# A change to a kernel

A Trainium2 kernel in raw Bass. Each change is traced through the code before it is run; then its result is given, and at the end why.

## The inputs

From the reference program:

~~~python
kernel_name = 'mk_xattn_seq_d1_seqx_r2_d3dc25'
_drawn_inputs = setup_inputs
def setup_inputs(seed: int=0):
    np.random.seed(seed)
    _w = jnp.asarray
    def _rec_inputs():
        import jax
        import jax.numpy as jnp
        _rk = jax.random.key(seed)
        x = -0.0003929 + 0.9999 * jax.random.normal(jax.random.fold_in(_rk, 1), (8, 512, 1024), jnp.float32)
        _lenS = 512 - jax.random.randint(jax.random.fold_in(_rk, 7), (8,), 0, max(1, 512 // 4) + 1, jnp.int32)
        _lenS2 = 512 - jax.random.randint(jax.random.fold_in(_rk, 8), (8,), 0, max(1, 512 // 4) + 1, jnp.int32)
        _ctx_2048P = jax.random.normal(jax.random.fold_in(_rk, 11), (8, 16, 1024), jnp.float32)
        _ctx_2048c = jax.random.dirichlet(jax.random.fold_in(_rk, 511), 0.3 * jnp.ones((16,), jnp.float32), (8, 512))
        _ctx_2048t = jnp.einsum('bsk,bkd->bsd', _ctx_2048c, _ctx_2048P)
        _ctx_2048t = _ctx_2048t * jax.lax.rsqrt(jnp.mean(jnp.square(_ctx_2048t)) + 1e-12) * 0.953939
        ctx_2048 = 2.81802e-05 + 1.00001 * (_ctx_2048t + 0.3 * jax.random.normal(jax.random.fold_in(_rk, 611), (8, 512, 1024), jnp.float32))
        return (x, ctx_2048)
    x, ctx_2048 = _rec_inputs()
    def _L0_xattn_setup():
        import jax, jax.numpy as jnp
        import numpy as np
        B, C1, C2, N = (8, 512, 512, 1024)
        D = C2 // 8
        key = jax.random.key(seed)
        ks = jax.random.split(key, 8)
        s1 = 1.0 / np.sqrt(C1)
        s2 = 1.0 / np.sqrt(C2)
        return {'x1': jax.random.normal(ks[0], (B, C1, N), jnp.float32), 'x2': jax.random.normal(ks[1], (B, C2, N), jnp.float32), 'Wq': jax.random.uniform(ks[2], (D, C1), jnp.float32, -s1, s1), 'bq': jax.random.uniform(ks[3], (D,), jnp.float32, -s1, s1), 'Wk': jax.random.uniform(ks[4], (D, C2), jnp.float32, -s2, s2), 'bk': jax.random.uniform(ks[5], (D,), jnp.float32, -s2, s2), 'Wv': jax.random.uniform(ks[6], (C1, C2), jnp.float32, -s2, s2), 'bv': jax.random.uniform(ks[7], (C1,), jnp.float32, -s2, s2)}
    _L0_xattn_all = _L0_xattn_setup()
    _L0_xattn_in = {k: v for k, v in _L0_xattn_all.items() if k in ('Wq', 'bq', 'Wk', 'bk', 'Wv', 'bv')}
    del _L0_xattn_all
    return {'x': x, 'ctx_2048': ctx_2048, 'L0_xattn_Wq': _L0_xattn_in['Wq'], 'L0_xattn_bq': _L0_xattn_in['bq'], 'L0_xattn_Wk': _L0_xattn_in['Wk'], 'L0_xattn_bk': _L0_xattn_in['bk'], 'L0_xattn_Wv': _L0_xattn_in['Wv'], 'L0_xattn_bv': _L0_xattn_in['bv']}
def setup_inputs(seed=0):
    import zlib
    import numpy as np
    out = dict(_drawn_inputs(seed))
    spreads = {}
    factors = {'L0_xattn_bq': 2.746, 'L0_xattn_bk': 8.0}
    for name, (base, spread) in spreads.items():
        noise = np.random.default_rng([zlib.crc32(name.encode()), seed]).standard_normal(out[name].shape)
        drawn = base * np.exp(spread * noise) if base else spread * noise
        out[name] = jnp.asarray(drawn.astype(out[name].dtype))
    for name, factor in factors.items():
        out[name] = (out[name] * factor).astype(out[name].dtype)
    return out
~~~

## The kernel

This version passes the check below. Parts that the changes do not touch are left out, as marked.

~~~python
from contextlib import ExitStack
import concourse.bass as bass
from concourse import mybir
F32 = mybir.dt.float32
F32R = mybir.dt.float32r
ACT = mybir.ActivationFunctionType
ALU = mybir.AluOpType
AX_X = mybir.AxisListType.X
B, C, N, D = 8, 512, 1024, 64
P = 128
KT = C // P
CT = C // P
MT = N // P
HALVES = 2
NH = N // HALVES
NT = NH // P
ST = HALVES * NT
OG = HALVES * CT
ACC = MT + OG
BANKS = 4
OUTS = 4
Q = 32
NQ = P // Q
PAIRS = MT // 2
DVE_PAIRS = PAIRS // 2 + PAIRS
MOVED = NQ * NQ * 16
V_BANK0 = (0, 1, 2, 3, 0, 1, 0, 1)
T_BANK0 = (2, 2, 2, 0)
def build(nc, x1_d, x2_d, wq_d, bq_d, wk_d, bk_d, wv_d, bv_d, out_d):
    with ExitStack() as ctx:
        def sb(name, shape, dt):
            return ctx.enter_context(nc.sbuf_tensor(name, shape, dt))
        def psum(name, shape):
            return ctx.enter_context(nc.psum_tensor(name, shape, F32))
        def sem(name):
            return ctx.enter_context(nc.semaphore(name))
        stage1 = sb("stage1", [P, KT, N], F32)
        stage2 = sb("stage2", [P, KT, N], F32)
        xs_hi = sb("xs_hi", [P, KT, N], F32R)
        xs_lo = sb("xs_lo", [P, KT, N], F32R)
        vt_hi = sb("vt_hi", [P, MT, C], F32R)
        vt_lo = sb("vt_lo", [P, MT, C], F32R)
        probs = sb("probs", [P, 2, N], F32)
# ... lines 44 to 48 left out
        k_hh = sb("k_hh", [P, N], F32R)
        k_ll = sb("k_ll", [P, N], F32R)
        cross = sb("cross", [D, N], F32)
        full = sb("full", [D, N], F32)
# ... lines 53 to 63 left out
        inv = sb("inv", [P, ST], F32)
# ... lines 65 to 67 left out
        probs0 = blocks[:].rearrange("p a t r -> p (a t r)").rearrange("p (t n) -> p t n", t=NT)
        x0_hi = pt_hi[:].rearrange("p (k a) n -> p k (a n)", k=KT)
        x0_lo = pt_lo[:].rearrange("p (k a) n -> p k (a n)", k=KT)
        acc_ps = psum("acc_ps", [P, BANKS, NH])
        s_ps = psum("s_ps", [P, 2, 2, NH])
# ... lines 73 to 99 left out
        s_x1hi = sem("s_x1hi")
        s_x1lo_e = sem("s_x1lo_e")
        s_x1lo_o = sem("s_x1lo_o")
        s_x2hi = sem("s_x2hi")
# ... lines 104 to 110 left out
        s_ksum = sem("s_ksum")
        s_qhi = sem("s_qhi")
        s_qlo = sem("s_qlo")
        s_khi = sem("s_khi")
        s_klo = sem("s_klo")
# ... lines 116 to 118 left out
        s_inv = sem("s_inv")
        s_norm = sem("s_norm")
        s_blk = sem("s_blk")
        s_phi = sem("s_phi")
        s_plo = sem("s_plo")
        s_plo_odd = sem("s_plo_odd")
        s_used = sem("s_used")
        s_v = sem("s_v")
        s_vhi = sem("s_vhi")
        s_o = sem("s_o")
        s_acc = sem("s_acc")
        block = ctx.enter_context(nc.Block())
        def turned(t):
            return acc_ps[:, T_BANK0[t]:T_BANK0[t] + 2, :].rearrange("p a (m r) -> p (a m) r", r=Q)
        def pt_tile(pt, t):
            return pt.rearrange("p m (i t r) -> p t (m i) r", i=NQ, t=NT)[:, t, :, :]
        def half_of(b, h):
            return b * HALVES + h
        @block.sync
        def _(sp):
            def load_x1(b, k):
                sp.dma_start(stage1[:, k, :], x1_d[b, k * P:(k + 1) * P, :]).then_inc(s_in1[k], 16)
            def load_x2(b, k):
                sp.dma_start(stage2[:, k, :], x2_d[b, k * P:(k + 1) * P, :]).then_inc(s_in2[k], 16)
            def residual(b, h, c):
                sp.dma_start(o_sb[:, c, :],
                             x1_d[b, c * P:(c + 1) * P, h * NH:(h + 1) * NH]).then_inc(s_res[c], 16)
            def next_residual(b, h, c):
                sp.wait_ge(s_out[c], half_of(b, h) * 16)
                residual(b, h, c)
            def store(b, h, c):
                sp.wait_ge(s_acc, b * ACC + BANKS + MT + h * CT + c + 1)
                sp.dma_start(out_d[b, c * P:(c + 1) * P, h * NH:(h + 1) * NH],
                             o_sb[:, c, :]).then_inc(s_out[c], 16)
            def move(b, h):
                sp.wait_ge(s_blk, half_of(b, h) * NT + NT)
                for i in range(NQ):
                    src = blocks[i * Q:(i + 1) * Q, :, :, :].rearrange("p (m j) t r -> p j m (t r)", j=NQ)
                    for j in range(NQ):
                        sp.dma_start(pt_raw[j * Q:(j + 1) * Q, :, i * P:(i + 1) * P],
                                     src[:, j, :, :]).then_inc(s_moved, 16)
            def next_x1(b, k):
                sp.wait_ge((s_x1lo_e, s_x1lo_o)[k % 2], b * 2 - 2 + k // 2 + 1)
                load_x1(b, k)
            def next_x2(b, k):
                sp.wait_ge((s_x2lo_e, s_x2lo_o)[k % 2], b * 2 - 2 + k // 2 + 1)
                load_x2(b, k)
            def batch(b, last):
                nb = b + 1
                if not last:
                    for k in range(KT):
                        next_x1(nb, k)
                    for k in (0, 2, 1, 3):
                        next_x2(nb, k)
                move(b, 1)
                store(b, 0, 0)
                store(b, 0, 1)
                next_residual(b, 1, 0)
                for c in (2, 3):
                    store(b, 0, c)
                    next_residual(b, 1, c - 1)
                store(b, 1, 0)
                next_residual(b, 1, 3)
                for c in range(1, CT):
                    store(b, 1, c)
                    if not last:
                        next_residual(nb, 0, c - 1)
                if not last:
                    move(nb, 0)
                    next_residual(nb, 0, CT - 1)
            def weight(k):
                sp.dma_start(wv_raw[:, k, :], wv_d[k * P:(k + 1) * P, :]).then_inc(s_wv[k], 16)
# ... lines 191 to 213 left out
        def _(pool):
            def low(out, src, hi):
                return nc.gpsimd.tensor_tensor(out, src, hi.bitcast(F32), ALU.subtract)
            nc.gpsimd.memset(ident[:], 0.0).then_inc(s_zero, 1)
            pool.wait_ge(s_zero, 1)
            nc.gpsimd.affine_select(out=ident[:], in_=ident[:], compare_op=ALU.not_equal, fill=1.0, base=0,
                                    pattern=[[-1, P]], channel_multiplier=1).then_inc(s_ident, 1)
            pool.wait_ge(s_wqhi, 1)
            low(wq_s[:, :, D:2 * D], wq_raw, wq_s[:, :, 0:D]).then_inc(s_wqlo, 1)
            for k in (0, 2):
                pool.wait_ge(s_x1hi, k + 1)
                low(x0_lo[:, k, :], stage1[:, k, :], x0_hi[:, k, :]).then_inc(s_x1lo_e, 1)
            def first_normalise(p, t):
                pool.wait_ge(s_inv, t + 1)
                nc.gpsimd.tensor_scalar(p, p, inv[:, t:t + 1], None, ALU.mult).then_inc(s_norm, 1)
            for t in range(NT):
                first_normalise(probs0[:, t, :], t)
            for t in (4, 5):
                first_normalise(probs[:, t % 2, :], t)
            def p_lo(b, j):
                pool.wait_ge(s_phi, half_of(b, 0) * PAIRS + j + 1)
                low(pt_lo[:, 2 * j:2 * j + 2, :], pt_raw[:, 2 * j:2 * j + 2, :],
                    pt_hi[:, 2 * j:2 * j + 2, :]).then_inc(s_plo_odd, 1)
            with pool.Fori(0, B - 1) as b:
                for k in (0, 2):
                    pool.wait_ge(s_x1hi, b * KT + KT + k + 1)
                    low(xs_lo[:, k, :], stage1[:, k, :], xs_hi[:, k, :]).then_inc(s_x1lo_e, 1)
                for i, k in enumerate((0, 2)):
                    pool.wait_ge(s_x2hi, b * KT + KT + i + 1)
                    low(xs_lo[:, k, :], stage2[:, k, :], xs_hi[:, k, :]).then_inc(s_x2lo_e, 1)
                p_lo(b + 1, 1)
                p_lo(b + 1, 3)
        @block.scalar
        def _(act):
            def copy(out, in_):
                return nc.scalar.activation(out, in_, ACT.Copy)
            def round_x1(b, k):
                act.wait_ge(s_in1[k], b * 16 + 16)
                copy(xs_hi[:, k, :], stage1[:, k, :]).then_inc(s_x1hi, 1)
            def round_x2(b, k):
                act.wait_ge(s_in2[k], b * 16 + 16)
                copy(xs_hi[:, k, :], stage2[:, k, :]).then_inc(s_x2hi, 1)
            def cross_rows(slot):
                return copy(cross[:], s_ps[D:2 * D, slot, :, :].rearrange("p a n -> p (a n)"))
            def q_cross(b):
                act.wait_ge(s_q, b + 1)
                cross_rows(0).then_inc(s_qcross, 1)
            def first_q_cross():
                act.wait_ge(s_ksum, 1)
                act.wait_ge(s_qa, 1)
                copy(cross[:, 0:NH], s_ps[D:2 * D, 1, 0, :]).then_inc(s_qcross_a, 1)
                act.wait_ge(s_q, 1)
                copy(cross[:, NH:N], s_ps[D:2 * D, 1, 1, :]).then_inc(s_qcross, 1)
            def first_q_high_a():
                act.wait_ge(s_qsum_a, 1)
                copy(q_st[0:D, 0:NH], full[:, 0:NH]).then_inc(s_qhi_a, 1)
            def first_q_high_b():
                act.wait_ge(s_qsum, 1)
                copy(q_st[0:D, NH:N], full[:, NH:N]).then_inc(s_qhi, 1)
            def first_k_cross():
                act.wait_ge(s_k, 1)
                cross_rows(0).then_inc(s_kcross, 1)
            def q_high(b):
                act.wait_ge(s_qsum, b + 1)
                copy(q_st[0:D, :], full[:]).then_inc(s_qhi, 1)
            def k_cross(b):
                act.wait_ge(s_k, b + 1)
                cross_rows(1).then_inc(s_kcross, 1)
            def k_high(b):
                act.wait_ge(s_ksum, b + 1)
                for half in range(2):
                    copy(k_hh[half * D:(half + 1) * D, :], full[:]).then_inc(s_khi, 1)
            def first_exp(t):
                act.wait_ge(s_max, t + 1)
                nc.scalar.activation(probs0[:, t, :], s_ps[:, t % 2, :, :].rearrange("p a n -> p (a n)"),
                                     ACT.Exp, bias=negmax[:, t:t + 1],
                                     accum_out=rowsum[:, t:t + 1]).then_inc(s_exp, 1)
            def first_normalise(t):
                act.wait_ge(s_inv, t + 1)
                nc.scalar.activation(probs[:, t % 2, :], probs[:, t % 2, :], ACT.Copy,
                                     scale=inv[:, t:t + 1]).then_inc(s_norm, 1)
            def exp(b, t):
                act.wait_ge(s_max, b * ST + t + 1)
                act.wait_ge(s_blk, b * ST + t - 1)
                nc.scalar.activation(probs[:, t % 2, :], s_ps[:, t % 2, :, :].rearrange("p a n -> p (a n)"),
                                     ACT.Exp, bias=negmax[:, t:t + 1],
                                     accum_out=rowsum[:, t:t + 1]).then_inc(s_exp, 1)
            def first_v_hi(m):
                act.wait_ge(s_v, m + 1)
                copy(vt_hi[:, m, :], acc_ps[:, V_BANK0[m], :]).then_inc(s_vhi, 1)
            def v_hi(b, m):
                act.wait_ge(s_v, b * MT + m + 1)
                copy(vt_hi[:, m, :], acc_ps[:, m % BANKS, :]).then_inc(s_vhi, 1)
            def p_hi(b, h, j):
                if j == 0:
                    act.wait_ge(s_moved, half_of(b, h) * MOVED)
                if j < PAIRS - 1:
                    act.wait_ge(s_used, half_of(b, h) * (PAIRS - 1) - (PAIRS - 1) + j + 1)
                else:
                    act.wait_ge(s_o, half_of(b, h) * CT)
                copy(pt_hi[:, 2 * j:2 * j + 2, :], pt_raw[:, 2 * j:2 * j + 2, :]).then_inc(s_phi, 1)
            def v_phase(b):
                v_hi(b, 1)
# ... lines 317 to 323 left out
                p_hi(b, 0, 2)
                p_hi(b, 0, 3)
                v_hi(b, 5)
                exp(b, 6)
                v_hi(b, 6)
                v_hi(b, 7)
            def batch(b, last, first=False):
                nb = b + 1
                if first:
                    round_x1(nb, 0)
                    round_x1(nb, 1)
                    exp(b, 6)
                    round_x1(nb, 2)
                    first_normalise(6)
                    exp(b, 7)
                    round_x1(nb, 3)
                    first_normalise(7)
                else:
                    if not last:
                        round_x1(nb, 0)
                        round_x1(nb, 1)
                    exp(b, 7)
                    if not last:
                        round_x1(nb, 2)
                        round_x1(nb, 3)
                if not last:
                    q_cross(nb)
                    round_x2(nb, 0)
                    q_high(nb)
                    round_x2(nb, 2)
                    round_x2(nb, 1)
                    round_x2(nb, 3)
                for j in range(PAIRS):
                    p_hi(b, 1, j)
                if last:
                    return
                k_cross(nb)
                k_high(nb)
                for t in range(NT):
                    exp(nb, t)
                v_hi(nb, 0)
                v_phase(nb)
            def first_p_hi(t):
                act.wait_ge(s_blk, t + 1)
                copy(pt_tile(pt_hi, t), turned(t)).then_inc(s_phi, 1)
            def first_x2_hi(k):
                act.wait_ge(s_in2[k], 16)
                cols = slice(NH if k == 0 else 0, N)
                copy(xs_hi[:, k, cols], stage2[:, k, cols]).then_inc(s_x2hi, 1)
            def weight_hi(k):
                act.wait_ge(s_wv[k], 16)
                copy(wv_hi[:, k, :], wv_raw[:, k, :]).then_inc(s_wvhi, 1)
            def first_x1_hi(k):
                act.wait_ge(s_in1[k], 16)
                copy(x0_hi[:, k, :], stage1[:, k, :]).then_inc(s_x1hi, 1)
            act.wait_ge(s_head, 16)
            copy(xs_hi[:, 0, 0:NH], stage2[:, 0, 0:NH]).then_inc(s_headhi, 1)
            weight_hi(0)
            act.wait_ge(s_wk, 16)
            copy(wk_s[:, :, 0:D], wk_raw).then_inc(s_wkhi, 1)
            first_x2_hi(0)
            for k in range(1, KT):
                first_x2_hi(k)
                weight_hi(k)
            first_x1_hi(0)
            act.wait_ge(s_wq, 16)
            copy(wq_s[:, :, 0:D], wq_raw).then_inc(s_wqhi, 1)
            first_x1_hi(1)
            first_k_cross()
            first_x1_hi(2)
            first_v_hi(0)
            first_x1_hi(3)
            first_v_hi(1)
            k_high(0)
            first_q_cross()
            first_v_hi(2)
            first_q_high_a()
            first_v_hi(3)
            first_q_high_b()
            first_v_hi(4)
            first_exp(0)
            first_exp(1)
            first_v_hi(5)
            first_p_hi(0)
            first_exp(2)
            first_exp(3)
            first_v_hi(6)
            first_p_hi(1)
            first_v_hi(7)
            first_p_hi(2)
            first_p_hi(3)
            exp(0, 4)
            exp(0, 5)
            batch(0, False, first=True)
            with act.Fori(1, B - 1) as b:
                batch(b, False)
            batch(B - 1, True)
        @block.vector
        def _(dve):
            def sub(out, a, hi):
                return nc.vector.tensor_tensor(out, a, hi.bitcast(F32), ALU.subtract)
            def join(bias, slot):
                return nc.vector.scalar_tensor_tensor(
                    out=full[:], in0=s_ps[0:D, slot, :, :].rearrange("p a n -> p (a n)"), scalar=bias[:, 0:1],
                    in1=cross[:], op0=ALU.add, op1=ALU.add)
            def q_sum(b):
                dve.wait_ge(s_qcross, b + 1)
                join(bias_q, 0).then_inc(s_qsum, 1)
            def first_q_sum():
                dve.wait_ge(s_bqv, 2 * 16)
                dve.wait_ge(s_klo, 2)
                dve.wait_ge(s_qcross_a, 1)
                nc.vector.scalar_tensor_tensor(
                    out=full[:, 0:NH], in0=s_ps[0:D, 1, 0, :], scalar=bias_q[:, 0:1], in1=cross[:, 0:NH],
                    op0=ALU.add, op1=ALU.add).then_inc(s_qsum_a, 1)
                dve.wait_ge(s_qcross, 1)
                nc.vector.scalar_tensor_tensor(
                    out=full[:, NH:N], in0=s_ps[0:D, 1, 1, :], scalar=bias_q[:, 0:1], in1=cross[:, NH:N],
                    op0=ALU.add, op1=ALU.add).then_inc(s_qsum, 1)
            def first_q_low_a():
                dve.wait_ge(s_qhi_a, 1)
                sub(q_st[D:2 * D, 0:NH], full[:, 0:NH], q_st[0:D, 0:NH]).then_inc(s_qlo_a, 1)
            def first_q_low_b():
                dve.wait_ge(s_qhi, 1)
                sub(q_st[D:2 * D, NH:N], full[:, NH:N], q_st[0:D, NH:N]).then_inc(s_qlo, 1)
            def first_k_sum():
                dve.wait_ge(s_bk, 16)
                dve.wait_ge(s_kcross, 1)
                join(bias_k, 0).then_inc(s_ksum, 1)
            def q_low(b):
                dve.wait_ge(s_qhi, b + 1)
                sub(q_st[D:2 * D, :], full[:], q_st[0:D, :]).then_inc(s_qlo, 1)
            def k_sum(b):
                dve.wait_ge(s_kcross, b + 1)
                join(bias_k, 1).then_inc(s_ksum, 1)
            def k_low(b):
                for half in range(2):
                    dve.wait_ge(s_khi, b * 2 + half + 1)
                    sub(k_ll[half * D:(half + 1) * D, :], full[:], k_hh[0:D, :]).then_inc(s_klo, 1)
            def low_x1(b, k):
                dve.wait_ge(s_x1hi, b * KT + k + 1)
                sub(xs_lo[:, k, :], stage1[:, k, :], xs_hi[:, k, :]).then_inc(s_x1lo_o, 1)
            def low_x2(b, k):
                dve.wait_ge(s_x2hi, b * KT + (1 if k == 0 else 4 if k == 3 else 3))
                sub(xs_lo[:, k, :], stage2[:, k, :], xs_hi[:, k, :]).then_inc((s_x2lo_e, s_x2lo_o)[k % 2], 1)
            def neg_max(b, t):
                dve.wait_ge(s_s, b * ST + t + 1)
                nc.vector.tensor_reduce(negmax[:, t:t + 1], s_ps[:, t % 2, :, :].rearrange("p a n -> p (a n)"),
                                        AX_X, ALU.max, negate=True).then_inc(s_max, 1)
            def inverse(t):
                dve.wait_ge(s_exp, t + 1)
                nc.vector.reciprocal(inv[:, t:t + 1], rowsum[:, t:t + 1]).then_inc(s_inv, 1)
            def normalise(b, t):
                dve.wait_ge(s_exp, b * ST + t + 1)
                nc.vector.reciprocal(inv[:, t:t + 1], rowsum[:, t:t + 1]).then_inc(s_inv, 1)
                dve.wait_ge(s_inv, b * ST + t + 1)
                nc.vector.tensor_scalar(probs[:, t % 2, :], probs[:, t % 2, :], inv[:, t:t + 1], None,
                                        ALU.mult).then_inc(s_norm, 1)
            def turn(b, t, first=False):
                h, i = t // NT, t % NT
                if i == 0 and not first:
                    dve.wait_ge(s_moved, half_of(b, h) * MOVED - MOVED)
                dve.wait_ge(s_norm, b * ST + t + 1)
                nc.vector.transpose(blocks[:, :, i, :],
                                    probs[:, t % 2, :].rearrange("p (j r) -> p j r", r=Q)).then_inc(s_blk, 1)
            def first_v_lo(m):
                dve.wait_ge(s_vhi, m + 1)
                sub(vt_lo[:, m, :], acc_ps[:, V_BANK0[m], :], vt_hi[:, m, :]).then_inc(s_acc, 1)
            def v_lo(b, m):
                dve.wait_ge(s_vhi, b * MT + m + 1)
                sub(vt_lo[:, m, :], acc_ps[:, m % BANKS, :], vt_hi[:, m, :]).then_inc(s_acc, 1)
            def p_lo(b, h, j):
                dve.wait_ge(s_phi, half_of(b, h) * PAIRS + j + 1)
                sub(pt_lo[:, 2 * j:2 * j + 2, :], pt_raw[:, 2 * j:2 * j + 2, :],
                    pt_hi[:, 2 * j:2 * j + 2, :]).then_inc(s_plo, 1)
            def out(b, h, c):
                dve.wait_ge(s_o, b * OG + h * CT + c + 1)
                dve.wait_ge(s_res[c], half_of(b, h) * 16 + 16)
                nc.vector.scalar_tensor_tensor(
                    out=o_sb[:, c, :], in0=acc_ps[:, c % BANKS, :], scalar=bias_v[:, c:c + 1],
                    in1=o_sb[:, c, :], op0=ALU.add, op1=ALU.add).then_inc(s_acc, 1)
            def v_phase(b):
                v_lo(b, 1)
# ... lines 507 to 516 left out
                p_lo(b, 0, 2)
                turn(b, 5)
                v_lo(b, 5)
                normalise(b, 6)
                v_lo(b, 6)
                neg_max(b, 7)
                turn(b, 6)
                v_lo(b, 7)
                normalise(b, 7)
            def batch(b, last):
                nb = b + 1
                dve.wait_ge(s_plo_odd, b * 2 + 2)
                turn(b, 7)
                if not last:
                    low_x1(nb, 1)
                    low_x1(nb, 3)
                out(b, 0, 0)
                out(b, 0, 1)
                if not last:
                    dve.wait_ge(s_klo, nb * 2)
                    q_sum(nb)
                    q_low(nb)
                    low_x2(nb, 1)
                for j in range(PAIRS):
                    p_lo(b, 1, j)
                if not last:
                    low_x2(nb, 3)
                out(b, 0, 2)
                out(b, 0, 3)
                out(b, 1, 0)
                if not last:
                    dve.wait_ge(s_qlo, nb + 1)
                    k_sum(nb)
                    k_low(nb)
                out(b, 1, 1)
                if last:
                    out(b, 1, 2)
                    out(b, 1, 3)
                    return
                neg_max(nb, 0)
                normalise(nb, 0)
                neg_max(nb, 1)
                turn(nb, 0)
                out(b, 1, 2)
                normalise(nb, 1)
                neg_max(nb, 2)
                turn(nb, 1)
                normalise(nb, 2)
                neg_max(nb, 3)
                turn(nb, 2)
                out(b, 1, 3)
                normalise(nb, 3)
                turn(nb, 3)
                v_lo(nb, 0)
                v_phase(nb)
            def first_p_lo(t):
                dve.wait_ge(s_phi, t + 1)
                sub(pt_tile(pt_lo, t), turned(t), pt_tile(pt_hi, t)).then_inc((s_plo, s_plo_odd)[t % 2], 1)
            def first_x2_lo(k):
                dve.wait_ge(s_x2hi, k + 1)
                cols = slice(NH if k == 0 else 0, N)
                sub(xs_lo[:, k, cols], stage2[:, k, cols], xs_hi[:, k, cols]).then_inc(
                    (s_x2lo_e, s_x2lo_o)[k % 2], 1)
            def weight_lo(k):
                dve.wait_ge(s_wvhi, k + 1)
                sub(wv_lo[:, k, :], wv_raw[:, k, :], wv_hi[:, k, :]).then_inc(s_wvlo, 1)
            def first_x1_lo(k):
                dve.wait_ge(s_x1hi, k + 1)
                sub(x0_lo[:, k, :], stage1[:, k, :], x0_hi[:, k, :]).then_inc(s_x1lo_o, 1)
            nc.vector.memset(probs[:, 0, 0:NH], 0.0).then_inc(s_warm, 1)
            nc.vector.memset(negmax[:], 0.0).then_inc(s_acc, BANKS)
            dve.wait_ge(s_headhi, 1)
            sub(xs_lo[:, 0, 0:NH], stage2[:, 0, 0:NH], xs_hi[:, 0, 0:NH]).then_inc(s_headlo, 1)
            weight_lo(0)
            dve.wait_ge(s_wkhi, 1)
            sub(wk_s[:, :, D:2 * D], wk_raw, wk_s[:, :, 0:D]).then_inc(s_wklo, 1)
            first_x2_lo(0)
            for k in range(1, KT):
                first_x2_lo(k)
                weight_lo(k)
            first_x1_lo(1)
            first_k_sum()
            first_v_lo(0)
            first_x1_lo(3)
            first_v_lo(1)
            k_low(0)
            first_q_sum()
            first_v_lo(2)
            first_q_low_a()
            first_v_lo(3)
            first_v_lo(4)
            neg_max(0, 0)
            neg_max(0, 1)
            first_q_low_b()
            inverse(0)
            inverse(1)
            first_v_lo(5)
            neg_max(0, 2)
            neg_max(0, 3)
            first_p_lo(0)
            inverse(2)
            first_v_lo(6)
            inverse(3)
            first_p_lo(1)
            first_v_lo(7)
            first_p_lo(2)
            first_p_lo(3)
            neg_max(0, 4)
            neg_max(0, 5)
            inverse(4)
            inverse(5)
            turn(0, 4, first=True)
            neg_max(0, 6)
            turn(0, 5)
            neg_max(0, 7)
            inverse(6)
            turn(0, 6)
            inverse(7)
            with dve.Fori(0, B - 1) as b:
                batch(b, False)
            batch(B - 1, True)
        @block.tensor
        def _(pe):
            def project_tile(weights, hi, lo, slot, k, by_rows=False):
                for part, x in enumerate((hi, lo)):
                    for h in range(HALVES):
                        cols = x[:, k, h * NH:(h + 1) * NH]
                        if by_rows:
                            cols = cols.rearrange("p (i t r) -> p t i r", i=NQ, t=NT)
                        mm = nc.tensor.matmul(s_ps[:, slot, h, :], weights[:, k, :], cols,
                                              start=(k == 0 and part == 0), stop=(k == KT - 1 and part == 1))
                return mm
            def scores(t):
                rows = q_st[:, t * P:(t + 1) * P]
                for h in range(HALVES):
                    cols = slice(h * NH, (h + 1) * NH)
                    nc.tensor.matmul(s_ps[:, t % 2, h, :], rows, k_hh[:, cols], start=True, stop=False)
                    mm = nc.tensor.matmul(s_ps[:, t % 2, h, :], rows, k_ll[:, cols], start=False, stop=True)
                mm.then_inc(s_s, 1)
            def scores_first(b, t):
                if t == 0:
                    pe.wait_ge(s_qsum, b + 1)
                    pe.wait_ge(s_qlo, b + 1)
                    pe.wait_ge(s_klo, b * 2 + 2)
                else:
                    pe.wait_ge(s_ksum, b + 1)
                scores(t)
            def scores_next(b, t):
                pe.wait_ge(s_exp, b * ST + t - 1)
                scores(t)
            def v_tile(m, k):
                cols = slice(m * P, (m + 1) * P)
                for x, w in ((xs_hi, wv_hi), (xs_hi, wv_lo), (xs_lo, wv_hi)):
                    mm = nc.tensor.matmul(acc_ps[:, m % BANKS, :], x[:, k, cols], w[:, k, :],
                                          start=(k == 0 and w is wv_hi and x is xs_hi),
                                          stop=(k == KT - 1 and x is xs_lo))
                return mm
            def v_group(b, m, part=None):
                if part != 1:
                    pe.wait_ge(s_acc, b * ACC + m + 1)
                for k in range(KT // 2 if part == 1 else 0, KT // 2 if part == 0 else KT):
                    mm = v_tile(m, k)
                if part != 0:
                    mm.then_inc(s_v, 1)
            def out_part(b, h, c, m):
                if m == 0:
                    pe.wait_ge(s_acc, b * ACC + MT + h * CT + c + 1)
                if c == 0:
                    if h == 0:
                        pe.wait_ge(s_acc, b * ACC + BANKS + m + 1)
                    if m % 2 == 0:
                        j = m // 2
                        if h == 1:
                            pe.wait_ge(s_plo, b * DVE_PAIRS + PAIRS // 2 + j + 1)
                        elif j % 2 == 0:
                            pe.wait_ge(s_plo, b * DVE_PAIRS + j // 2 + 1)
                        else:
                            pe.wait_ge(s_plo_odd, b * 2 + j // 2 + 1)
                cols = slice(c * P, (c + 1) * P)
                for v, p in ((vt_hi, pt_hi), (vt_hi, pt_lo), (vt_lo, pt_hi)):
# ... lines 697 to 699 left out
                if m == MT - 1:
                    mm.then_inc(s_o, 1)
                elif c == CT - 1 and m % 2:
                    mm.then_inc(s_used, 1)
            def q_next(b):
                pe.wait_ge(s_exp, b * ST - 1)
                for k in range(KT):
                    pe.wait_ge((s_x1lo_e, s_x1lo_o)[k % 2], b * 2 + k // 2 + 1)
                    mm = project_tile(wq_s, xs_hi, xs_lo, 0, k, by_rows=True)
                mm.then_inc(s_q, 1)
            def k_next(b):
                pe.wait_ge(s_exp, b * ST)
                for k in range(KT):
                    pe.wait_ge((s_x2lo_e, s_x2lo_o)[k % 2], b * 2 + k // 2 + 1)
                    mm = project_tile(wk_s, xs_hi, xs_lo, 1, k)
                mm.then_inc(s_k, 1)
            def v_phase(b):
                for m in range(1, MT):
                    v_group(b, m)
                    if m in (1, 2, 4, 5):
                        scores_next(b, NT + (1, 2, 4, 5).index(m))
            def batch(b, last, first=False):
                nb = b + 1
                for c in range(CT):
                    for m in range(MT):
                        if first and (c, m) == (0, 6):
                            scores_next(0, 6)
                        if first and (c, m) == (1, 0):
                            scores_next(0, 7)
                        if (c, m) == (2, 0) and not last:
                            q_next(nb)
                        out_part(b, 0, c, m)
                for c in range(CT):
                    for m in range(MT):
                        if not last:
                            if (c, m) == (1, 0):
                                k_next(nb)
                            if (c, m) == (2, 3):
                                scores_first(nb, 0)
                            if (c, m) == (2, 6):
                                scores_first(nb, 1)
                            if (c, m) == (3, 1):
                                scores_next(nb, 2)
                            if (c, m) == (3, 5):
                                scores_next(nb, 3)
                        out_part(b, 1, c, m)
                if last:
                    return
                v_group(nb, 0)
                v_phase(nb)
            def first_turn(t):
                pe.wait_ge(s_norm, t + 1)
                if t == 0:
                    pe.wait_ge(s_acc, BANKS + 4)
                elif t == 3:
                    pe.wait_ge(s_acc, BANKS + MT)
                else:
                    pe.wait_ge((s_plo, s_plo_odd)[(t - 1) % 2], 1)
                for m in range(MT):
                    mm = nc.tensor.transpose(acc_ps[:, T_BANK0[t] + m // NT, (m % NT) * P:(m % NT + 1) * P],
                                             probs0[:, t, m * P:(m + 1) * P], ident[:])
                mm.then_inc(s_blk, 1)
            def first_k(k, part):
                for h in range(HALVES):
                    mm = nc.tensor.matmul(s_ps[:, 0, h, :], wk_s[:, k, :],
                                          (xs_hi, xs_lo)[part][:, k, h * NH:(h + 1) * NH],
                                          start=(k == 0 and part == 0), stop=(k == KT - 1 and part == 1))
                return mm
            def first_v_term(k, x, w):
                for m in range(BANKS):
                    nc.tensor.matmul(acc_ps[:, m, :], x[:, k, m * P:(m + 1) * P], w[:, k, :],
                                     start=(k == 0 and x is xs_hi and w is wv_hi), stop=False)
            def first_v_last(m):
                k = KT - 1
                for x, w in ((xs_hi, wv_hi), (xs_lo, wv_hi), (xs_hi, wv_lo)):
                    mm = nc.tensor.matmul(acc_ps[:, m, :], x[:, k, m * P:(m + 1) * P], w[:, k, :],
                                          start=False, stop=(w is wv_lo))
                mm.then_inc(s_v, 1)
            def first_v_group(m, part=None):
                if part != 1:
                    pe.wait_ge(s_acc, BANKS + (1, 2, 5, 6)[m - 4])
                for k in range(KT // 2 if part == 1 else 0, KT // 2 if part == 0 else KT):
                    for x, w in ((xs_hi, wv_hi), (xs_hi, wv_lo), (xs_lo, wv_hi)):
                        mm = nc.tensor.matmul(acc_ps[:, V_BANK0[m], :], x[:, k, m * P:(m + 1) * P], w[:, k, :],
                                              start=(k == 0 and x is xs_hi and w is wv_hi),
                                              stop=(k == KT - 1 and x is xs_lo))
                if part != 0:
                    mm.then_inc(s_v, 1)
            def first_q(k):
                pe.wait_ge((s_x1lo_e, s_x1lo_o)[k % 2], k // 2 + 1)
                for h in range(HALVES):
                    for part, x in enumerate((x0_hi, x0_lo)):
                        cols = x[:, k, h * NH:(h + 1) * NH].rearrange("p (i t r) -> p t i r", i=NQ, t=NT)
                        mm = nc.tensor.matmul(s_ps[:, 1, h, :], wq_s[:, k, :], cols,
                                              start=(k == 0 and part == 0), stop=(k == KT - 1 and part == 1))
                    if k == KT - 1:
                        mm.then_inc((s_qa, s_q)[h], 1)
            pe.wait_ge(s_warm, 1)
            for i in range(2):
                nc.tensor.matmul(s_ps[:, 1, i, :], probs[:, 0, 0:P], probs[:, 0, 0:NH], start=True, stop=True)
            pe.wait_ge(s_acc, BANKS)
            pe.wait_ge(s_headhi, 1)
            pe.wait_ge(s_wvhi, 1)
# ... lines 803 to 807 left out
            pe.wait_ge(s_wklo, 1)
            pe.wait_ge(s_x2hi, 1)
            first_k(0, 0)
            pe.wait_ge(s_x2lo_e, 1)
            first_k(0, 1)
            for k in (1, 2):
                pe.wait_ge(s_x2hi, k + 1)
                first_k(k, 0)
                pe.wait_ge(s_wvhi, k + 1)
# ... lines 817 to 821 left out
                first_v_term(k, xs_hi, wv_lo)
            pe.wait_ge(s_x2hi, KT)
            first_k(KT - 1, 0)
            pe.wait_ge(s_x2lo_o, 2)
            first_k(KT - 1, 1).then_inc(s_k, 1)
            pe.wait_ge(s_wvlo, KT)
            for m in range(BANKS):
                first_v_last(m)
            pe.wait_ge(s_wqlo, 1)
            first_q(0)
            first_q(1)
            first_v_group(4, part=0)
            first_q(2)
            first_q(3)
            first_v_group(4, part=1)
            first_v_group(5, part=0)
            pe.wait_ge(s_klo, 2)
            pe.wait_ge(s_qlo_a, 1)
            scores(0)
            pe.wait_ge(s_qsum, 1)
            scores(1)
            first_v_group(5, part=1)
            scores_next(0, 2)
            first_v_group(6, part=0)
            pe.wait_ge(s_ident, 1)
            first_turn(0)
            scores_next(0, 3)
            first_v_group(6, part=1)
            first_turn(1)
            first_v_group(7)
            first_turn(2)
            first_turn(3)
            pe.wait_ge(s_qlo, 1)
            scores_next(0, 4)
            scores_next(0, 5)
            pe.wait_ge(s_plo, 2)
            pe.wait_ge(s_plo_odd, 2)
            batch(0, False, first=True)
            with pe.Fori(1, B - 1) as b:
                batch(b, False)
            batch(B - 1, True)
_INS = ["x", "ctx_2048", "L0_xattn_Wq", "L0_xattn_bq", "L0_xattn_Wk", "L0_xattn_bk", "L0_xattn_Wv", "L0_xattn_bv"]
def kernel(**inputs):
    import numpy as _np
    import concourse.bacc as _bacc
    from concourse import mybir as _mybir
# ... lines 868 to 870 left out
    for name in _INS:
# ... lines 872 to 880 left out
        args.append(nc.dram_tensor(f"in_{name}_dram", a.shape, _mybir.dt.from_np(a.dtype), kind="ExternalInput").ap())
    out = nc.dram_tensor("out_dram", (B, C, N), F32, kind="ExternalOutput").ap()
# ... lines 883 to 886 left out
~~~

## The check

Each version is built for the chip and then run in the instruction-level simulator with its race detector on. The run must end, and the outputs must be finite and agree with the reference within bounds. A version can fail by a data race, a semaphore race, a deadlock, NaN or inf, wrong values, a read of memory that it has not written, or a refusal by the build. The simulator fills memory that was never written with NaN and refuses most reads of bytes that still belong to an earlier tile.

## Change 1, to the kernel above

~~~diff
--- before.py
+++ after.py
@@ -25,7 +25,6 @@
 DVE_PAIRS = PAIRS // 2 + PAIRS
 MOVED = NQ * NQ * 16
 V_BANK0 = (0, 1, 2, 3, 0, 1, 0, 1)
-T_BANK0 = (2, 2, 2, 0)
 def build(nc, x1_d, x2_d, wq_d, bq_d, wk_d, bk_d, wv_d, bv_d, out_d):
     with ExitStack() as ctx:
         def sb(name, shape, dt):
@@ -128,8 +127,10 @@
         s_o = sem("s_o")
         s_acc = sem("s_acc")
         block = ctx.enter_context(nc.Block())
+        def t_banks(t):
+            return acc_ps[:, 2:4, :] if t < 2 else s_ps[:, t % 2, :, :]
         def turned(t):
-            return acc_ps[:, T_BANK0[t]:T_BANK0[t] + 2, :].rearrange("p a (m r) -> p (a m) r", r=Q)
+            return t_banks(t).rearrange("p a (m r) -> p (a m) r", r=Q)
         def pt_tile(pt, t):
             return pt.rearrange("p m (i t r) -> p t (m i) r", i=NQ, t=NT)[:, t, :, :]
         def half_of(b, h):
@@ -220,29 +221,26 @@
                                     pattern=[[-1, P]], channel_multiplier=1).then_inc(s_ident, 1)
             pool.wait_ge(s_wqhi, 1)
             low(wq_s[:, :, D:2 * D], wq_raw, wq_s[:, :, 0:D]).then_inc(s_wqlo, 1)
-            for k in (0, 2):
-                pool.wait_ge(s_x1hi, k + 1)
-                low(x0_lo[:, k, :], stage1[:, k, :], x0_hi[:, k, :]).then_inc(s_x1lo_e, 1)
-            def first_normalise(p, t):
-                pool.wait_ge(s_inv, t + 1)
-                nc.gpsimd.tensor_scalar(p, p, inv[:, t:t + 1], None, ALU.mult).then_inc(s_norm, 1)
-            for t in range(NT):
-                first_normalise(probs0[:, t, :], t)
-            for t in (4, 5):
-                first_normalise(probs[:, t % 2, :], t)
             def p_lo(b, j):
                 pool.wait_ge(s_phi, half_of(b, 0) * PAIRS + j + 1)
                 low(pt_lo[:, 2 * j:2 * j + 2, :], pt_raw[:, 2 * j:2 * j + 2, :],
                     pt_hi[:, 2 * j:2 * j + 2, :]).then_inc(s_plo_odd, 1)
-            with pool.Fori(0, B - 1) as b:
-                for k in (0, 2):
-                    pool.wait_ge(s_x1hi, b * KT + KT + k + 1)
-                    low(xs_lo[:, k, :], stage1[:, k, :], xs_hi[:, k, :]).then_inc(s_x1lo_e, 1)
+            def x1_lo(b, k):
+                pool.wait_ge(s_x1hi, b * KT + k + 1)
+                low(xs_lo[:, k, :], stage1[:, k, :], xs_hi[:, k, :]).then_inc((s_x1lo_e, s_x1lo_o)[k % 2], 1)
+            def rest(b):
                 for i, k in enumerate((0, 2)):
-                    pool.wait_ge(s_x2hi, b * KT + KT + i + 1)
+                    pool.wait_ge(s_x2hi, b * KT + i + 1)
                     low(xs_lo[:, k, :], stage2[:, k, :], xs_hi[:, k, :]).then_inc(s_x2lo_e, 1)
-                p_lo(b + 1, 1)
-                p_lo(b + 1, 3)
+                p_lo(b, 1)
+                p_lo(b, 3)
+            for k in range(KT - 1):
+                x1_lo(1, k)
+            rest(1)
+            with pool.Fori(2, B) as b:
+                x1_lo(b, 0)
+                x1_lo(b, 2)
+                rest(b)
         @block.scalar
         def _(act):
             def copy(out, in_):
@@ -270,6 +268,12 @@
             def first_q_high_b():
                 act.wait_ge(s_qsum, 1)
                 copy(q_st[0:D, NH:N], full[:, NH:N]).then_inc(s_qhi, 1)
+            def first_k_high(half):
+                act.wait_ge(s_ksum, 1)
+                copy(k_hh[half * D:(half + 1) * D, :], full[:]).then_inc(s_khi, 1)
+            def first_k_lo_copy():
+                act.wait_ge(s_klo, 1)
+                copy(k_ll[D:2 * D, :], k_ll[0:D, :].bitcast(F32)).then_inc(s_klo, 1)
             def first_k_cross():
                 act.wait_ge(s_k, 1)
                 cross_rows(0).then_inc(s_kcross, 1)
@@ -330,14 +334,8 @@
             def batch(b, last, first=False):
                 nb = b + 1
                 if first:
-                    round_x1(nb, 0)
-                    round_x1(nb, 1)
-                    exp(b, 6)
                     round_x1(nb, 2)
-                    first_normalise(6)
-                    exp(b, 7)
                     round_x1(nb, 3)
-                    first_normalise(7)
                 else:
                     if not last:
                         round_x1(nb, 0)
@@ -389,17 +387,19 @@
             act.wait_ge(s_wq, 16)
             copy(wq_s[:, :, 0:D], wq_raw).then_inc(s_wqhi, 1)
             first_x1_hi(1)
+            first_x1_hi(2)
             first_k_cross()
-            first_x1_hi(2)
             first_v_hi(0)
             first_x1_hi(3)
+            first_k_high(0)
             first_v_hi(1)
-            k_high(0)
+            first_k_high(1)
+            first_v_hi(2)
             first_q_cross()
-            first_v_hi(2)
             first_q_high_a()
+            first_k_lo_copy()
+            first_q_high_b()
             first_v_hi(3)
-            first_q_high_b()
             first_v_hi(4)
             first_exp(0)
             first_exp(1)
@@ -409,11 +409,19 @@
             first_exp(3)
             first_v_hi(6)
             first_p_hi(1)
-            first_v_hi(7)
             first_p_hi(2)
             first_p_hi(3)
+            first_v_hi(7)
+            round_x1(1, 0)
+            round_x1(1, 1)
             exp(0, 4)
             exp(0, 5)
+            first_normalise(4)
+            exp(0, 6)
+            first_normalise(5)
+            exp(0, 7)
+            first_normalise(6)
+            first_normalise(7)
             batch(0, False, first=True)
             with act.Fori(1, B - 1) as b:
                 batch(b, False)
@@ -431,7 +439,8 @@
                 join(bias_q, 0).then_inc(s_qsum, 1)
             def first_q_sum():
                 dve.wait_ge(s_bqv, 2 * 16)
-                dve.wait_ge(s_klo, 2)
+                dve.wait_ge(s_khi, 2)
+                dve.wait_ge(s_klo, 1)
                 dve.wait_ge(s_qcross_a, 1)
                 nc.vector.scalar_tensor_tensor(
                     out=full[:, 0:NH], in0=s_ps[0:D, 1, 0, :], scalar=bias_q[:, 0:1], in1=cross[:, 0:NH],
@@ -446,6 +455,9 @@
             def first_q_low_b():
                 dve.wait_ge(s_qhi, 1)
                 sub(q_st[D:2 * D, NH:N], full[:, NH:N], q_st[0:D, NH:N]).then_inc(s_qlo, 1)
+            def first_k_low():
+                dve.wait_ge(s_khi, 1)
+                sub(k_ll[0:D, :], full[:], k_hh[0:D, :]).then_inc(s_klo, 1)
             def first_k_sum():
                 dve.wait_ge(s_bk, 16)
                 dve.wait_ge(s_kcross, 1)
@@ -478,6 +490,11 @@
                 nc.vector.reciprocal(inv[:, t:t + 1], rowsum[:, t:t + 1]).then_inc(s_inv, 1)
                 dve.wait_ge(s_inv, b * ST + t + 1)
                 nc.vector.tensor_scalar(probs[:, t % 2, :], probs[:, t % 2, :], inv[:, t:t + 1], None,
+                                        ALU.mult).then_inc(s_norm, 1)
+            def first_normalise(t):
+                inverse(t)
+                dve.wait_ge(s_inv, t + 1)
+                nc.vector.tensor_scalar(probs0[:, t, :], probs0[:, t, :], inv[:, t:t + 1], None,
                                         ALU.mult).then_inc(s_norm, 1)
             def turn(b, t, first=False):
                 h, i = t // NT, t % NT
@@ -523,12 +540,15 @@
                 turn(b, 6)
                 v_lo(b, 7)
                 normalise(b, 7)
-            def batch(b, last):
+            def batch(b, last, first=False):
                 nb = b + 1
                 dve.wait_ge(s_plo_odd, b * 2 + 2)
                 turn(b, 7)
                 if not last:
-                    low_x1(nb, 1)
+                    if first:
+                        dve.wait_ge(s_x1lo_o, 3)
+                    else:
+                        low_x1(nb, 1)
                     low_x1(nb, 3)
                 out(b, 0, 0)
                 out(b, 0, 1)
@@ -582,7 +602,7 @@
                 sub(wv_lo[:, k, :], wv_raw[:, k, :], wv_hi[:, k, :]).then_inc(s_wvlo, 1)
             def first_x1_lo(k):
                 dve.wait_ge(s_x1hi, k + 1)
-                sub(x0_lo[:, k, :], stage1[:, k, :], x0_hi[:, k, :]).then_inc(s_x1lo_o, 1)
+                sub(x0_lo[:, k, :], stage1[:, k, :], x0_hi[:, k, :]).then_inc((s_x1lo_e, s_x1lo_o)[k % 2], 1)
             nc.vector.memset(probs[:, 0, 0:NH], 0.0).then_inc(s_warm, 1)
             nc.vector.memset(negmax[:], 0.0).then_inc(s_acc, BANKS)
             dve.wait_ge(s_headhi, 1)
@@ -594,45 +614,47 @@
             for k in range(1, KT):
                 first_x2_lo(k)
                 weight_lo(k)
-            first_x1_lo(1)
+            for k in range(KT - 1):
+                first_x1_lo(k)
             first_k_sum()
             first_v_lo(0)
             first_x1_lo(3)
             first_v_lo(1)
-            k_low(0)
+            first_k_low()
             first_q_sum()
+            first_q_low_a()
             first_v_lo(2)
-            first_q_low_a()
             first_v_lo(3)
-            first_v_lo(4)
             neg_max(0, 0)
             neg_max(0, 1)
-            first_q_low_b()
-            inverse(0)
-            inverse(1)
+            first_v_lo(4)
+            first_normalise(0)
+            first_normalise(1)
+            neg_max(0, 2)
             first_v_lo(5)
-            neg_max(0, 2)
             neg_max(0, 3)
             first_p_lo(0)
-            inverse(2)
+            first_normalise(2)
+            first_normalise(3)
             first_v_lo(6)
-            inverse(3)
             first_p_lo(1)
-            first_v_lo(7)
+            first_q_low_b()
             first_p_lo(2)
             first_p_lo(3)
+            first_v_lo(7)
             neg_max(0, 4)
             neg_max(0, 5)
             inverse(4)
+            neg_max(0, 6)
             inverse(5)
             turn(0, 4, first=True)
-            neg_max(0, 6)
+            neg_max(0, 7)
             turn(0, 5)
-            neg_max(0, 7)
             inverse(6)
+            inverse(7)
             turn(0, 6)
-            inverse(7)
-            with dve.Fori(0, B - 1) as b:
+            batch(0, False, first=True)
+            with dve.Fori(1, B - 1) as b:
                 batch(b, False)
             batch(B - 1, True)
         @block.tensor
@@ -722,7 +744,9 @@
                 nb = b + 1
                 for c in range(CT):
                     for m in range(MT):
-                        if first and (c, m) == (0, 6):
+                        if first and (c, m) == (0, 1):
+                            scores(5)
+                        if first and (c, m) == (0, 5):
                             scores_next(0, 6)
                         if first and (c, m) == (1, 0):
                             scores_next(0, 7)
@@ -751,12 +775,10 @@
                 pe.wait_ge(s_norm, t + 1)
                 if t == 0:
                     pe.wait_ge(s_acc, BANKS + 4)
-                elif t == 3:
-                    pe.wait_ge(s_acc, BANKS + MT)
-                else:
-                    pe.wait_ge((s_plo, s_plo_odd)[(t - 1) % 2], 1)
+                elif t == 1:
+                    pe.wait_ge(s_plo, 1)
                 for m in range(MT):
-                    mm = nc.tensor.transpose(acc_ps[:, T_BANK0[t] + m // NT, (m % NT) * P:(m % NT + 1) * P],
+                    mm = nc.tensor.transpose(t_banks(t)[:, m // NT, (m % NT) * P:(m % NT + 1) * P],
                                              probs0[:, t, m * P:(m + 1) * P], ident[:])
                 mm.then_inc(s_blk, 1)
             def first_k(k, part):
@@ -830,8 +852,8 @@
             pe.wait_ge(s_wqlo, 1)
             first_q(0)
             first_q(1)
+            first_q(2)
             first_v_group(4, part=0)
-            first_q(2)
             first_q(3)
             first_v_group(4, part=1)
             first_v_group(5, part=0)
@@ -847,14 +869,14 @@
             first_turn(0)
             scores_next(0, 3)
             first_v_group(6, part=1)
+            first_v_group(7, part=0)
             first_turn(1)
-            first_v_group(7)
             first_turn(2)
             first_turn(3)
+            first_v_group(7, part=1)
             pe.wait_ge(s_qlo, 1)
-            scores_next(0, 4)
-            scores_next(0, 5)
             pe.wait_ge(s_plo, 2)
+            scores(4)
             pe.wait_ge(s_plo_odd, 2)
             batch(0, False, first=True)
             with pe.Fori(1, B - 1) as b:
~~~

### Trace

1. The diff, in order.
 - `T_BANK0` goes. `t_banks(t)` puts turns 0 and 1 in `acc_ps` banks 2 and 3, turn 2 in `s_ps` slot 0 and turn 3 in slot 1.
 - Pool loses the first x1 lows and `first_normalise`. It gains `x1_lo(1, 0..2)` and a peeled `rest(1)`, then `Fori(2, B)`.
 - ACT gains `first_k_high`, `first_k_lo_copy` and an earlier `round_x1(1,0..1)`. Normalises 6 and 7 and `exp(0,6)`, `exp(0,7)` move before `batch`, and ACT takes normalises 4 and 5 over from Pool.
 - DVE gains normalises 0 to 3, `first_k_low`, all the first x1 lows, a reordered head and a peeled `batch(0)`. `first_q_sum` has new waits.
 - PE moves `scores(5)`, 6 and 7 into `batch(0)`, drops the `BANKS + MT` wait and two `s_plo` waits, and splits `first_v_group(7)`.

2. Transposes into `s_ps`: can turn 2 overwrite scores still being read? `first_turn(2)` waits `s_norm` 3. DVE's third increment follows `inverse(2)`, whose `s_exp` wait is 3, so `exp(2)` has read slot 0; `neg_max(0,2)` preceded it. Turn 3 likewise needs norm 4, hence `exp(3)` on slot 1. Turn 1 reuses banks 2 and 3 after `s_plo` 1, which is `first_p_lo(0)`, itself behind `first_p_hi(0)`. No reader is overtaken.

3. Scores after the transposes. `scores(4)` writes slot 0 after `pe.wait_ge(s_plo, 2)`: increments are p_lo 0 and 2, and p_lo(2) waited `s_phi` 3. `scores(5)` writes slot 1 at (0,1), after `s_plo_odd` 2, which is p_lo 1 and 3. Scores 6 needs `s_exp` 5 and scores 7 needs 6, so exps 4 and 5 have read. `s_qlo` 1 was waited for before `scores(4)`; tiles 0 to 3 use q columns 0:512 only, covered by `s_qlo_a`. Two engines touching one bank and quadrant would raise the collision the Trainium skill's PSUM page describes; these waits keep them apart.

4. The removed `s_acc` 12 wait: does out c=0 overwrite V data? Bank 0 last held V tile 6. `out_part(0,0,0,0)` itself waits only 9. But `s_plo_odd` 2 means `first_p_lo(3)`, and DVE's order is v_lo(6), p_lo(1), `first_q_low_b`, p_lo(2), p_lo(3). VectorE is a strict FIFO by the Trainium skill's TensorE page, and p_lo(3)'s semaphore comes after v_lo(6). Bank 1 holds V tile 7, whose `first_v_lo(7)` is now after p_lo(3). Out c=1 starts after c=0, m=7, which waits `BANKS + 7 + 1` = 12, hence all eight v_lo. The same m waits cover every `vt` read. Banks 2 and 3 come later still. (Operand lines of `out_part` are partly left out; the bank follows from `out`'s `c % BANKS`.)

5. V groups 6 and 7: m=6 waits 9 = v_lo(4) on bank 0, m=7 waits 10 = v_lo(5) on bank 1. DVE's new order keeps v_lo 0 to 7 ascending, so the counts still name the right tiles. Group 7's half-open accumulation sits in bank 1 while transposes write bank pair 2, 3 and `s_ps`; a first-matmul clear is per bank, so its bits survive.

6. `s_klo` now has two writers. DVE's `first_k_low` waits `s_khi` 1 and takes it to 1. ACT waits 1, reads `k_ll[0:D]`, writes `k_ll[D:2D]` and takes it to 2. PE waits 2. DVE's next increments come after its own `s_klo` 2 wait in batch 0. `full` may be overwritten by `first_q_sum` only once ACT's two k copies are done: `s_khi` 2 says so, and `s_klo` 1 covers DVE's read. The copy carries the same residual values into rows 64 to 127; an SBUF copy is legal on ScalarE.

7. x1 for batch 1. `s_x1hi` is 4 after the head, then 5, 6 (rounds 0, 1), 7, 8. Pool waits 5, 6, 7. Could `round_x1(1,0)` destroy x2 in `xs_hi`? ACT is past `first_v_hi(7)`, `s_v` 8, so every V matmul has ended. Pool writes `xs_lo` after that. `s_x1lo_o`: DVE gives 1 and 2, Pool gives 3, DVE waits 3, then gives 4 with `low_x1(1,3)`. PE's `first_q(3)` needed `s_x1lo_o` 2 and leads to `s_q`, ACT and Pool, so Pool's increment cannot come early. Even: DVE 1, 2, Pool 3, 4, then two a batch. SP's `next_x1(2,1)` waits 3, met only by Pool. For b=2 Pool waits 9 and 11, DVE 10 and 12; the last trip, b=7, is of the same form: 29 and 31. `rest(1)` waits `s_x2hi` 5, 6 and `s_phi` 10, 12, as the old first trip did.

8. Head liveness. PE's `first_q(3)` needs v_lo(0), then x1 low 3; ACT supplies `first_v_hi(0)` and `first_x1_hi(3)` before its k copies. q cross, q sum, `first_q_high_a`, `first_k_lo_copy` and `first_q_low_a` then free `scores(0)`. ACT's `first_v_hi(4)` needs group 4 only; exps 0 and 1 need maxes 0 and 1, which DVE issues after v_lo(3). Scores 2 needs exp 1, group 6 needs v_lo(4), turn 0 needs norm 1, scores 3 needs exp 2. Neg_max 3 precedes p_lo(0), which needs turn 0, already issued before scores 3. Group 7's first half needs v_lo(5), before neg_max 3. Turn 1 needs p_lo(0); turns 2 and 3 need norms 3 and 4. `first_v_hi(7)` follows p_hi(3), and group 7 ends after turn 3. No cycle closes.

9. Tail of batch 0's softmax. ACT: exp4, exp5, norm4, exp6, norm5, exp7, norm6, norm7. DVE: inverse4, neg_max6, inverse5, turn4, neg_max7, turn5, inverse6, inverse7, turn6, turn7. exp6 needs `s_blk` 5 = turn4, which needs norm 5 from ACT's norm4, issued earlier. neg_max7 needs scores 7, which needs `s_exp` 6 and out c=0, with v_lo(7) already issued ahead. turn5 needs norm5, after exp6; exp7 needs `s_blk` 6 = turn5. inverse7 needs exp7. turn6 needs norm6, free by then. PE's transposes of `probs0` ended before turn4 writes `blocks`, through p_lo(3). `s_norm` passes from DVE (1 to 4) to ACT (5 to 8) ordered through turns, scores and `s_inv` 5. DVE's later 9 follows its own wait for 8 in turn7.

10. Delayed `first_q_low_b` still reads `full[:, NH:N]` before `q_sum(1)`: PE's `s_qlo` 1 wait precedes `scores(4)`, and neg_max 4 waits for that score. `first_normalise` on DVE waits `s_inv` before using the fresh scalar, which VectorE's stale-read warning requires.

11. No fault was found. The riskiest accesses are out c=0 and c=1 on banks 0 and 1 without the removed `BANKS + MT` wait; `pe.wait_ge(s_plo_odd, 2)` and the m=7 wait of 12 close them. The forecast is a pass.

Verdict before the run: it passes the check (chance of passing: 88 in 100).

### Result

The version passed the check. It also gave the right result on a Trainium2 chip.

## Why change 1 passed

A near version failed with a semaphore race:

~~~text
SemaphoreRace: DVE (I-819) increments semaphore 144:s_x1lo_o from 3 to 4 and is not ordered after PE (I-1536)'s wait for it >= 3, which can be met by Pool (I-308) (incremented it to 3) and also by this update: on hardware the wait may pass after either.
~~~

From that version to this one:

~~~diff
--- before.py
+++ after.py
@@ -546,5 +546,7 @@
                 turn(b, 7)
                 if not last:
-                    if not first:
+                    if first:
+                        dve.wait_ge(s_x1lo_o, 3)
+                    else:
                         low_x1(nb, 1)
                     low_x1(nb, 3)
@@ -637,7 +639,7 @@
             first_v_lo(6)
             first_p_lo(1)
+            first_q_low_b()
             first_p_lo(2)
             first_p_lo(3)
-            first_q_low_b()
             first_v_lo(7)
             neg_max(0, 4)
~~~

The place where the near version broke is `s_x1lo_o`, which only DVE incremented before the change and which Pool now also increments once. In the head DVE takes it to 2 with `first_x1_lo(1)` and `first_x1_lo(3)`. Pool's `x1_lo(1, 1)` takes it to 3, and DVE's `low_x1(1, 3)` takes it to 4. PE's `q_next(1)` waits for 3 at k=1, meaning `xs_lo[:, 1, :]` is ready; `next_x1(2, 1)` waits for the same 3 before refilling `stage1[:, 1, :]`.

In `batch(0, False, first=True)` the line `dve.wait_ge(s_x1lo_o, 3)` puts DVE's increment after Pool's. The third increment can then only be Pool's, so a wait for 3 always covers Pool's write.

The near version had only `if not first:` around `low_x1(nb, 1)`, so DVE went to `low_x1(1, 3)` behind `s_x1hi` 8 with nothing tying it to Pool. The message names that DVE update from 3 to 4 against PE's wait for 3, which Pool's update can also meet; that this wait is `q_next(1)` is likely, read from the count. The rule comes from the message: a wait that either of two unordered increments can meet is a race. The other hunk only moves `first_q_low_b()`, which does not touch `s_x1lo_o`. Removing the wait in the passing version was not run separately.

The trace in hindsight. Step 7 decided it: "DVE gives 1 and 2, Pool gives 3, DVE waits 3, then gives 4" is the protection that the near version lacked. Step 11 ranked the output banks as riskier, yet the near version's failure was at `s_x1lo_o`.

Two statements in step 1 are false. It says that PE moves `scores(5)`, 6 and 7 into `batch(0)`; only `scores(5)` moves in, since 6 and 7 were already there: 6 goes from (0, 6) to (0, 5) and 7 stays at (1, 0). It also says that the change drops "two `s_plo` waits". The `first_turn` hunk drops one such wait, on `s_plo_odd` at t=2; t=1 keeps `pe.wait_ge(s_plo, 1)`.

Step 4 noted that `out_part`'s operand lines are partly left out and took the bank from `out`. The pass settles that doubt for the simulator run, and the chip run gave the right result.

To carry over. When one increment in a semaphore's sequence moves to another engine, check that the old engine's next increment is ordered after the moved one or after the wait for the middle count; otherwise a wait for the middle count can be met by the wrong write.
